# A change to a kernel

A Trainium2 kernel in Tile. Each change is traced through the code before it is run; then its result is given, and at the end why.

## The reference

~~~python
import numpy as np
import jax
import jax.numpy as jnp
def _softmax(x, axis=-1):
    return jax.nn.softmax(x, axis=axis)
def _gelu(x):
    return jax.nn.gelu(x, approximate=True)
def _silu(x):
    return jax.nn.silu(x)
def _sigmoid(x):
    return jax.nn.sigmoid(x)
def _layernorm(x, axis=-1, eps=1e-05):
    m = jnp.mean(x, axis=axis, keepdims=True)
    v = jnp.var(x, axis=axis, keepdims=True)
    return (x - m) / jnp.sqrt(v + eps)
def _scatter_add(tgt, idx, src, axis=0):
    return tgt.at[idx].add(src)
def _segment_sum(src, seg, n):
    return jax.ops.segment_sum(src, seg, n)
kernel_name = 'mk_adaln_ffn_d1_seqx_r4_a64aa8'
def setup_inputs(seed: int=0):
    np.random.seed(seed)
    _w = jnp.asarray
    def _rec_inputs():
        import jax
        import jax.numpy as jnp
        _rk = jax.random.key(seed)
        x = -0.000125 + 0.9999 * jax.random.normal(jax.random.fold_in(_rk, 1), (8, 256, 1024), jnp.float32)
        _lenS = 256 - jax.random.randint(jax.random.fold_in(_rk, 7), (8,), 0, max(1, 256 // 4) + 1, jnp.int32)
        _lenS2 = 256 - jax.random.randint(jax.random.fold_in(_rk, 8), (8,), 0, max(1, 256 // 4) + 1, jnp.int32)
        itok_B_3_7 = jax.random.randint(jax.random.fold_in(_rk, 11), (8,), 3, 8, jnp.int32)
        return (x, itok_B_3_7)
    x, itok_B_3_7 = _rec_inputs()
    def _L0_cond_setup():
        import jax, jax.numpy as jnp
        import numpy as np
        MAX_LORAS, OUT, IN = (8, 1024, 1024)
        B, S = (4, 512)
        key = jax.random.key(seed)
        k1, k2, k3 = jax.random.split(key, 3)
        x = jax.random.normal(k1, (B, S, IN), dtype=jnp.float32)
        weight = jax.random.normal(k2, (MAX_LORAS, OUT, IN), dtype=jnp.float32) * 0.02
        adapter_ids = jax.random.randint(k3, (B,), 0, MAX_LORAS, dtype=jnp.int32)
        return {'x': x, 'weight': weight, 'adapter_ids': adapter_ids}
    _L0_cond_all = _L0_cond_setup()
    _L0_cond_in = {k: v for k, v in _L0_cond_all.items() if k in ('weight',)}
    del _L0_cond_all
    def _L0_ffn_setup():
        import jax, jax.numpy as jnp
        import numpy as np
        HIDDEN = 1024
        MOE_INTER = 256
        SHARED_INTER = 1024
        NUM_EXPERTS = 16
        TOP_K = 2
        def _moe_forward(x, gate_w, w_gate_up, w_down, shared_w_gate_up, shared_w_down):
            orig_shape = x.shape
            x2 = x.reshape(-1, orig_shape[-1])
            gu_s = x2 @ shared_w_gate_up.T
            g_s, u_s = jnp.split(gu_s, 2, axis=-1)
            shared_out = jax.nn.silu(g_s) * u_s @ shared_w_down.T
            logits = x2 @ gate_w.T
            probs = jax.nn.softmax(logits, axis=-1)
            topk_vals, topk_idx = jax.lax.top_k(probs, TOP_K)
            topk_vals = topk_vals / jnp.sum(topk_vals, axis=-1, keepdims=True)
            combine = jnp.sum(jax.nn.one_hot(topk_idx, NUM_EXPERTS, dtype=x2.dtype) * topk_vals[..., None], axis=1)
            gu = jnp.einsum('th,eih->eti', x2, w_gate_up)
            g, u = jnp.split(gu, 2, axis=-1)
            act = jax.nn.silu(g) * u
            out_e = jnp.einsum('eti,ehi->eth', act, w_down)
            moe_out = jnp.einsum('eth,te->th', out_e, combine)
            return (moe_out + shared_out).reshape(orig_shape)
        key = jax.random.key(seed)
        ks = jax.random.split(key, 6)
        s = 0.02
        hidden_states = jax.random.normal(ks[0], (2, 512, HIDDEN), dtype=jnp.float32)
        gate_w = jax.random.normal(ks[1], (NUM_EXPERTS, HIDDEN), dtype=jnp.float32) * s
        w_gate_up = jax.random.normal(ks[2], (NUM_EXPERTS, 2 * MOE_INTER, HIDDEN), dtype=jnp.float32) * s
        w_down = jax.random.normal(ks[3], (NUM_EXPERTS, HIDDEN, MOE_INTER), dtype=jnp.float32) * s
        shared_w_gate_up = jax.random.normal(ks[4], (2 * SHARED_INTER, HIDDEN), dtype=jnp.float32) * s
        shared_w_down = jax.random.normal(ks[5], (HIDDEN, SHARED_INTER), dtype=jnp.float32) * s
        return {'hidden_states': hidden_states, 'gate_w': gate_w, 'w_gate_up': w_gate_up, 'w_down': w_down, 'shared_w_gate_up': shared_w_gate_up, 'shared_w_down': shared_w_down}
    _L0_ffn_all = _L0_ffn_setup()
    _L0_ffn_in = {k: v for k, v in _L0_ffn_all.items() if k in ('gate_w', 'w_gate_up', 'w_down', 'shared_w_gate_up', 'shared_w_down')}
    del _L0_ffn_all
    return {'x': x, 'itok_B_3_7': itok_B_3_7, 'L0_cond_weight': _L0_cond_in['weight'], 'L0_ffn_gate_w': _L0_ffn_in['gate_w'], 'L0_ffn_w_gate_up': _L0_ffn_in['w_gate_up'], 'L0_ffn_w_down': _L0_ffn_in['w_down'], 'L0_ffn_shared_w_gate_up': _L0_ffn_in['shared_w_gate_up'], 'L0_ffn_shared_w_down': _L0_ffn_in['shared_w_down']}
def reference(x, itok_B_3_7, L0_cond_weight, L0_ffn_gate_w, L0_ffn_w_gate_up, L0_ffn_w_down, L0_ffn_shared_w_gate_up, L0_ffn_shared_w_down):
    import jax
    import jax.numpy as jnp
    def _L0_cond_ref(x, weight, adapter_ids):
        import jax, jax.numpy as jnp
        import numpy as np
        MAX_LORAS, OUT, IN = (8, 1024, 1024)
        B, S = (4, 512)
        w = weight[adapter_ids]
        return jnp.einsum('bsi,boi->bso', x, w)
    def _L0_ffn_ref(hidden_states, gate_w, w_gate_up, w_down, shared_w_gate_up, shared_w_down):
        import jax, jax.numpy as jnp
        import numpy as np
        HIDDEN = 1024
        MOE_INTER = 256
        SHARED_INTER = 1024
        NUM_EXPERTS = 16
        TOP_K = 2
        def _moe_forward(x, gate_w, w_gate_up, w_down, shared_w_gate_up, shared_w_down):
            orig_shape = x.shape
            x2 = x.reshape(-1, orig_shape[-1])
            gu_s = x2 @ shared_w_gate_up.T
            g_s, u_s = jnp.split(gu_s, 2, axis=-1)
            shared_out = jax.nn.silu(g_s) * u_s @ shared_w_down.T
            logits = x2 @ gate_w.T
            probs = jax.nn.softmax(logits, axis=-1)
            topk_vals, topk_idx = jax.lax.top_k(probs, TOP_K)
            topk_vals = topk_vals / jnp.sum(topk_vals, axis=-1, keepdims=True)
            combine = jnp.sum(jax.nn.one_hot(topk_idx, NUM_EXPERTS, dtype=x2.dtype) * topk_vals[..., None], axis=1)
            gu = jnp.einsum('th,eih->eti', x2, w_gate_up)
            g, u = jnp.split(gu, 2, axis=-1)
            act = jax.nn.silu(g) * u
            out_e = jnp.einsum('eti,ehi->eth', act, w_down)
            moe_out = jnp.einsum('eth,te->th', out_e, combine)
            return (moe_out + shared_out).reshape(orig_shape)
        return _moe_forward(hidden_states, gate_w, w_gate_up, w_down, shared_w_gate_up, shared_w_down)
    x = x + _L0_ffn_ref(_L0_cond_ref(x, L0_cond_weight, itok_B_3_7), L0_ffn_gate_w, L0_ffn_w_gate_up, L0_ffn_w_down, L0_ffn_shared_w_gate_up, L0_ffn_shared_w_down)
    return x
_drawn_inputs = setup_inputs
def setup_inputs(seed=0):
    import zlib
    import numpy as np
    out = dict(_drawn_inputs(seed))
    spreads = {}
    factors = {'L0_ffn_gate_w': 2.98, 'L0_ffn_w_gate_up': 2.81, 'L0_ffn_w_down': 2.802}
    for name, (base, spread) in spreads.items():
        noise = np.random.default_rng([zlib.crc32(name.encode()), seed]).standard_normal(out[name].shape)
        drawn = base * np.exp(spread * noise) if base else spread * noise
        out[name] = jnp.asarray(drawn.astype(out[name].dtype))
    for name, factor in factors.items():
        out[name] = (out[name] * factor).astype(out[name].dtype)
    return out
~~~

## The kernel

This version passes the check below. Parts that the changes do not touch are left out, as marked.

~~~python
from contextlib import ExitStack, nullcontext
import concourse.bass as bass
import concourse.tile as tile
from concourse import mybir
from concourse.bass import ds
from concourse.masks import make_identity, make_upper_triangular
from concourse._compat import with_exitstack
F32 = mybir.dt.float32
FR = mybir.dt.float32r
BF = mybir.dt.bfloat16
I32 = mybir.dt.int32
AF = mybir.ActivationFunctionType
ALU = mybir.AluOpType
AX = mybir.AxisListType
P = 128
B, S, H = 8, 256, 1024
T = B * S
E, I, SI = 16, 256, 1024
NA = 8
NC = H // P
GN = 4
GT = T // GN
NB = GT // P
CAPS = (304, 296, 288, 288, 280, 280, 272, 272, 264, 264, 264, 256, 256, 256, 256, 256)
CAP = max(CAPS)
MAIN = 2 * P
ENTRIES = -(-CAP // 32) * 32
SLOTS = -(-(T + CAP) // ENTRIES) * ENTRIES
ROWS = [-(-cap // 32) * 32 for cap in CAPS]
ROW0 = [sum(ROWS[:n]) for n in range(E + 1)]
ZROW = ROW0[E]
PAD = 4 * T
@with_exitstack
def adapter_moe_kernel(ctx: ExitStack, tc: tile.TileContext, xT, x, itok, wc, gate, wgu, wd, sgu, sd, out):
    nc = tc.nc
    def pool(name, bufs, side="left"):
        p = tc.tile_pool(name=name, bufs=bufs, side=side, reuse_waits="tile")
        return p, p.__enter__()
    def close(*ps):
        for p in ps:
            p[0].__exit__(None, None, None)
    rpad = pool("rpad", 1, "right")
    rpad[1].tile([P, 120], F32, tag="rpad", name="rpad")
    cpool = ctx.enter_context(tc.tile_pool(name="cpool", bufs=1))
    wst = ctx.enter_context(tc.tile_pool(name="wst", bufs=4))
    whl = ctx.enter_context(tc.tile_pool(name="whl", bufs=5))
    ttp = ctx.enter_context(tc.tile_pool(name="ttp", bufs=1))
    mid = ctx.enter_context(tc.tile_pool(name="mid", bufs=2))
    sml = ctx.enter_context(tc.tile_pool(name="sml", bufs=2))
    lpad = ctx.enter_context(tc.tile_pool(name="lpad", bufs=1))
    lpad.tile([P, 48], F32, tag="lpad", name="lpad")
    pacc = ctx.enter_context(tc.tile_pool(name="pacc", bufs=1, space=bass.MemoryType.PSUM))
    psm = ctx.enter_context(tc.tile_pool(name="psm", bufs=1, space=bass.MemoryType.PSUM))
    dram = ctx.enter_context(tc.tile_pool(name="dram", bufs=1, space=bass.MemoryType.DRAM))
    y_d = dram.tile([T // P + 1, 4, P, 256], F32, tag="y_d", name="y_d")
    comb_d = dram.tile([T + P, E], F32, tag="comb_d", name="comb_d")
    tab_d = dram.tile([E * SLOTS, 2], I32, tag="tab_d", name="tab_d")
    os_d = dram.tile([ZROW + 16, H], F32, tag="os_d", name="os_d")
    xs_d = dram.tile([T, H], F32, tag="xs_d", name="xs_d")
    ss_d = dram.tile([4, 4, P, 1024], F32, tag="ss_d", name="ss_d")
    banks = [pacc.tile([P, 512], F32, tag=f"acc{k}", name=f"acc{k}") for k in range(7)]
    turn = [0]
    def bank():
        turn[0] += 1
        return banks[turn[0] % 7]
    last_cast, last_split, last_load = [None], [None], [None]
    in_order = [True]
    def split(hi, lo, src):
        last_cast[0] = nc.scalar.copy(hi, src).ins
        last_split[0] = nc.vector.tensor_tensor(lo, src, hi.bitcast(F32), op=ALU.subtract).ins
        return last_split[0]
    def held(*works):
        with tc.issue_after(last_split[0]):
            for work in works:
                work()
    last_product = [None]
    homes, loads, last_gather, marks = [whl], [0], [None], []
    between = []
    def load_first(xsrc, wsrc, staged):
        pieces = []
        for src, (stage, tag) in ((xsrc, staged), (wsrc, (wst, "wst"))):
            st = stage.tile([P, 1024], F32, tag=tag, name="st")
            loads[0] += 1
            pieces.append((src, st, homes[loads[0] % len(homes)].tile([P, 2, 1024], FR, tag="whl", name="hl")))
# ... lines 85 to 91 left out
    def load_w(src, staged=(wst, "wst")):
        st = staged[0].tile([P, 1024], F32, tag=staged[1], name="st")
        loads[0] += 1
        hl = homes[loads[0] % len(homes)].tile([P, 2, 1024], FR, tag="whl", name="hl")
        with tc.issue_after(last_load[0].ins) if in_order[0] else nullcontext():
            last_load[0] = nc.sync.dma_start(st, src)
        end = split(hl[:, 0, :], hl[:, 1, :], st)
        work = between.pop(0) if between else None
        if work:
            with tc.issue_after(end):
                work()
        return hl
    def after_loads(work):
        def later():
            with tc.issue_after(last_load[0].ins):
                work()
        return later
    def mm3(ps, lhs, rhs, first, last):
        nc.tensor.matmul(ps, lhs[0], rhs[0], start=first, stop=False)
        nc.tensor.matmul(ps, lhs[0], rhs[1], start=False, stop=False)
        last_product[0] = nc.tensor.matmul(ps, lhs[1], rhs[0], start=False, stop=last).ins
    cpool.tile([P, 96], F32, tag="cpad", name="cpad")
    gpk = cpool.tile([P, NC * 2 * E + P + 80], FR, tag="gpk", name="gpk")
    tri = cpool.tile([P, P], BF, tag="tri", name="tri")
    ones = cpool.tile([P, P], BF, tag="ones", name="ones")
    it_sb = cpool.tile([1, B], I32, tag="it_sb", name="it_sb")
    last_load[0] = nc.sync.dma_start(it_sb, itok)
    nc.gpsimd.memset(ones, 1.0)
    warm = psm.tile([P, 4, P], F32, tag="sm", name="warm")
    for k in range(16):
        nc.tensor.matmul(warm, ones, ones[:, :].rearrange("p (o n) -> p o n", o=1).to_broadcast([P, 4, P]), start=True, stop=True)
    cpool.tile([P, 80], F32, tag="cpad1", name="cpad1")
    ident = cpool.tile([P, 2 * E], F32, tag="ident", name="ident")
    tid = [cpool.tile([P, T // P, 2], I32, tag=f"tid{r}", name=f"tid{r}") for r in range(2)]
    rev = cpool.tile([P, NB, E], F32, tag="rev", name="rev")
    caps = cpool.tile([P, E], F32, tag="caps", name="caps")
    row0 = cpool.tile([P, E], F32, tag="row0", name="row0")
    oneh = [cpool.tile([P, T // P, E], BF, tag=f"oneh{r}", name=f"oneh{r}") for r in range(2)]
    ranks = [cpool.tile([P, T // P], F32, tag=f"ranks{r}", name=f"ranks{r}") for r in range(2)]
    places = [cpool.tile([P, T // P], I32, tag=f"places{r}", name=f"places{r}") for r in range(2)]
    s1i = cpool.tile([P, T // P], I32, tag="s1i", name="s1i")
    s2i = cpool.tile([P, T // P], I32, tag="s2i", name="s2i")
    c1, c2 = (t[:, :, 1:2].bitcast(F32).rearrange("p a o -> p (a o)") for t in tid)
    seg = cpool.tile([P, 1], F32, tag="seg", name="seg")
    msum = cpool.tile([P, E], BF, tag="msum", name="msum")
    cw = cpool.tile([P, 2, E], F32, tag="cw", name="cw")
    cwt = cpool.tile([P, ENTRIES // 32, 32], F32, tag="cwt", name="cwt")
    ix = cpool.tile([P, E, 10], I32, tag="ix", name="ix")
    def constants(ring):
# ... lines 141 to 143 left out
        tri_f = ring.tile([P, 1024], F32, tag="op", name="tri_f")
# ... lines 145 to 149 left out
        rt = ring.tile([P, 1024], I32, tag="op", name="rt")
# ... lines 151 to 160 left out
    def tables(ring):
        gst = ring.tile([P, 1024], F32, tag="op", name="gst")
        gv.append(gst[:, : NC * E].rearrange("p (c e) -> p c e", c=NC))
        nc.sync.dma_start(gv[0], gate)
        ti = ring.tile([P, 1024], I32, tag="op", name="ti")
        tw = ti[:, : 2 * E * SLOTS // P].rearrange("p (f o) -> p f o", o=2)
        nc.gpsimd.memset(tw[:, :, 0], PAD)
        nc.gpsimd.memset(tw[:, :, 1], 0)
        nc.sync.dma_start(tab_d.rearrange("(p f) o -> p f o", p=P), tw)
    def gate_operands():
        gs = gpk[:, : NC * 2 * E].rearrange("p (c l e) -> p l c e", c=NC, l=2)
        split(gs[:, 0], gs[:, 1], gv[0])
    def zeros(ys):
        zr = ys.tile([P, 1024], F32, tag="yr", name="zr")
        nc.gpsimd.memset(zr, 0.0)
        nc.gpsimd.dma_start(y_d[T // P].rearrange("a p f -> p a f"), zr[:, :].rearrange("p (a f) -> p a f", a=4))
        nc.gpsimd.dma_start(comb_d[T : T + P, :], zr[:, :E])
        nc.gpsimd.dma_start(os_d[ZROW : ZROW + 16, :], zr[:16, :])
    def transpose_to(dst, r, nt):
        nc.vector.transpose(
            dst.rearrange("p b (t i) -> p t b i", t=nt),
            r[:, : nt * 256].rearrange("p (t b j) -> p t b j", t=nt, b=NC),
        )
    tt = ttp.tile([P, 2, 1024], F32, tag="tt", name="tt")
    side = [0]
    def transposed(r, nt):
        side[0] ^= 1
        tv = tt[:, side[0], : NC * 32 * nt].rearrange("p (b n) -> p b n", b=NC)
        transpose_to(tv, r, nt)
        return tv
    def transpose_rows(yt, r, nt, n, off):
        tv = transposed(r, nt)
        split(yt[:, 0, :, off : off + n], yt[:, 1, :, off : off + n], tv[:, :, :n])
    def cond(b, rows, staged=(wst, "wst")):
        aid = []
        def weights(k):
            if not aid:
                aid.append(nc.values_load(it_sb[0:1, b : b + 1], engines=(mybir.EngineType.SP,), min_val=0, max_val=NA - 1))
            return wc[ds(aid[0], 1), k].rearrange("a p f -> p (a f)")
        if b == 0:
            x0, w0 = load_first(lambda: xT[b, :, 0, :], lambda: weights(0), staged)
            xt = [x0]
        else:
            xt, w0 = [load_w(xT[b, :, 0, :], staged)], None
        yrow = [rows.tile([P, 1024], F32, tag="yrow", name=f"yrow{k}") for k in range(2)]
        for h in range(2):
            ps = [bank() for k in range(2)]
            for q in range(4):
                if h == 0 and q == 2:
                    xt.append(load_w(xT[b, :, 1, :], staged))
                w = w0 if w0 and h == q == 0 else load_w(weights(h * 4 + q))
                for k in range(2):
# ... lines 213 to 226 left out
    def route_part(lp, n0, get, n, chunks=range(NC)):
        for c in chunks:
            for l in range(2):
                nc.tensor.matmul(
                    lp[:, n0 : n0 + n],
                    gpk[:, c * 2 * E : c * 2 * E + P],
                    get(c)[l],
                    start=(c == 0 and l == 0),
                    stop=(c == NC - 1 and l == 1),
                )
    def route(g, lp):
        ls = mid.tile([P, 512], F32, tag="mid", name="ls")
        nc.scalar.copy(ls[: 2 * E, :], lp[: 2 * E, :])
        lt = psm.tile([P, NB, 2 * E], F32, tag="sm", name="lt")
        for k in range(NB):
            nc.tensor.transpose(lt[:, k, :], ls[: 2 * E, k * P : (k + 1) * P], ident[: 2 * E, :])
        def t3(name):
            return sml.tile([P, NB, E], F32, tag=name, name=name, bufs=1)
        def t2(name, dt=F32):
            return sml.tile([P, NB], dt, tag=name, name=name, bufs=1)
        def bc(a):
            return a[:, :].rearrange("p (n o) -> p n o", o=1).to_broadcast([P, NB, E])
# ... lines 249 to 252 left out
        v.tensor_tensor(lg, lt[:, :, 0:E], lg, op=ALU.add)
        mx, sm, rs = t2("mx"), t2("sm_"), t2("rs")
        v.tensor_reduce(mx, lg, axis=AX.X, op=ALU.max)
        v.tensor_tensor(lg, lg, bc(mx), op=ALU.subtract)
        nc.scalar.activation(pr, lg, AF.Exp)
        v.tensor_reduce(sm, pr, axis=AX.X, op=ALU.add)
        v.reciprocal(rs, sm)
        v.tensor_tensor(pr, pr, bc(rs), op=ALU.mult)
        m, kk = [t2("m1"), t2("m2")], [t2("k1"), t2("k2")]
        for r in range(2):
# ... lines 263 to 280 left out
        mk = sml.tile([P, NB, E], BF, tag="mk", name="mk", bufs=1)
        v.tensor_tensor(mk, oh[0], oh[1], op=ALU.add)
        rk = psm.tile([P, NB, E], F32, tag="sm", name="rk")
# ... lines 284 to 312 left out
    def scatter(g):
        with tc.issue_after(last_rows[0]):
            scatter_now(g)
    def scatter_now(g):
        for r in range(2):
            for tb in range(g * NB, (g + 1) * NB):
                i = nc.gpsimd.indirect_dma_start(
                    out=tab_d[:, :],
                    out_offset=bass.IndirectOffsetOnAxis(ap=places[r][:, tb : tb + 1], axis=0),
                    in_=tid[r][:, tb, :],
                    in_offset=None,
                ).ins
                for j in marks:
                    tc.declare_no_dep(i, j, reason="different places")
                marks.append(i)
    last_rows = [None]
    def y_block(tb, ys):
        r = ys.tile([P, 1024], F32, tag="yr", name="yr")
        last_rows[0] = nc.gpsimd.dma_start(r, y_d[tb].rearrange("a (i t) f -> (a i) (t f)", t=4)).ins
        return r
    def operand_half(ring, src, k):
        op = ring.tile([P, 2, 2, 512], FR, tag="op", name="op")
        split(op[:, 0], op[:, 1], src[:, 2 * k : 2 * k + 2, :])
        return op
    def operand(ring, src):
        return [operand_half(ring, src, k) for k in range(2)]
    def chunk(ops, c):
        return [ops[c // 2][:, l, c % 2, :] for l in range(2)]
    lps = {}
    def half_works(g, k, src):
        t = []
        def operands():
            for q in range(2):
                rb = whl.tile([P, 2, 4, 2 * P], FR, tag="whl", name="rb")
                split(rb[:, 0], rb[:, 1], src[:, 4 * q : 4 * q + 4, :])
                t.append(rb)
        def products():
            if k == 0:
                lps[g] = logits()
            with tc.issue_after(last_product[0]):
                route_part(lps[g], k * 2 * P, lambda c: [t[c // 4][:, l, c % 4, :] for l in range(2)], 2 * P)
        return operands, products
    def half_steps(g, k, src):
        t = []
        def operands():
            t.append(whl.tile([P, 2, 4, 2 * P], FR, tag="whl", name="rb"))
            q = len(t) - 1
            split(t[q][:, 0], t[q][:, 1], src[:, 4 * q : 4 * q + 4, :])
        def products():
            q = len(t) - 1
            if k == q == 0:
                lps[g] = logits()
            with tc.issue_after(last_product[0]):
                route_part(lps[g], k * 2 * P, lambda c: [t[q][:, l, c % 4, :] for l in range(2)], 2 * P, range(4 * q, 4 * q + 4))
        return operands, both(products, operands), products
    def choices(g):
        return lambda: route(g, lps[g])
    def batch_rows(b, ys, dst):
        def work(r, k):
            return lambda: transpose_to(dst[:, :, k * P : (k + 1) * P], r, 4)
        return [work(y_block(2 * b + k, ys), k) for k in range(2)]
    def logits():
        return psm.tile([P, GT], F32, tag="sm", name="lp")
    def both(*works):
        def work():
            for w in works:
                w()
        return work
    class Up:
        def __init__(self, first, raw, X, S, G, ring, ys, g0):
            self.t1 = self.t4 = None
            self.first, self.raw, self.X, self.S, self.G, self.ring, self.ys, self.g0 = first, raw, X, S, G, ring, ys, g0
            if first:
                s, at = ([a[:, 2 * k : 2 * k + 2, :].rearrange("p a n -> p (a n)") for k in range(a.shape[1] // 2)] for a in (S, self.half(0, 0)))
                self.spare = [s, s, s[2:] + at, [s[3]] + at + [None]]
        def rows(self, n):
            for k in range(2):
                for work in batch_rows((self.g0 + n) * 2 + k, self.ys, self.place(n, k)):
                    work()
        def place(self, n, k):
            return self.raw[n][:, :, k * 2 * P : (k + 1) * 2 * P]
        def half(self, k, n):
            return self.raw[n][:, 4 * k : 4 * k + 4, :]
        def begin(self):
            both(*self.begin_work())()
        def begin_work(self):
            self.b11, self.b21 = [], []
            return [lambda t=t, r=r, k=k: t.append(operand_half(self.ring, self.half(r, 0), k)) for r, t in enumerate((self.b11, self.b21)) for k in range(2)]
        def sums_work(self):
            def work(a, b, c):
                return lambda: nc.vector.tensor_tensor(a, b, c, op=ALU.subtract)
            works = []
            for k in range(2):
                q = slice(2 * k, 2 * k + 2)
                b11, b12, b21, b22 = (self.half(r, n)[:, q, :] for r, n in ((0, 0), (0, 1), (1, 0), (1, 1)))
                t = self.S[:, q, :]
                works += [work(b12, b12, b11), work(t, b22, b12), work(b21, b21, t), work(b11, t, b11)]
            return [works[k] for k in (0, 4, 1, 2, 3, 5, 6, 7)]
        def sums_operands(self):
            self.t2 = operand(self.ring, self.S[:, 0:4, :])
            self.t3 = operand(self.ring, self.half(0, 0))
        def sums(self):
            for work in self.sums_work():
                work()
            self.sums_operands()
        def product(self, ps, w, m, ops, first):
            for c in range(4):
                lhs = [w[:, l, (4 * m + c) * P : (4 * m + c + 1) * P] for l in range(2)]
                rhs = chunk(ops, c)
                for i, (x, y) in enumerate(((0, 0), (0, 1), (1, 0))):
                    last_product[0] = nc.tensor.matmul(ps, lhs[x], rhs[y], start=(first and c == 0 and i == 0), stop=(c == 3 and i == 2), skip_group_check=True).ins
        def sums_fetch(self, u):
            a = self.spare[u]
            if a[3] is None:
                a[3] = wst.tile([P, 1024], F32, tag="wst", name="a22")
            for st, src in zip(a, ((0, 0), (1, 0), (0, 1), (1, 1))):
                nc.sync.dma_start(st, sgu[src[0], src[1], u])
        def sums_weights(self, u):
            a11, a21, a12, a22 = self.spare[u]
            def sum_to(i, a, b, c, op=ALU.subtract):
                nc.vector.tensor_tensor(a, b, c, op=op)
                nc.gpsimd.dma_start(ss_d[i, u], a)
            def one():
                sum_to(2, a11, a11, a21)
                sum_to(0, a21, a21, a22, ALU.add)
            def two():
                sum_to(1, a22, a22, a11)
                sum_to(3, a12, a12, a22)
            return one, two
        def sum_operand(self, st):
            hl = whl.tile([P, 2, 1024], FR, tag="whl", name="shl")
            split(hl[:, 0, :], hl[:, 1, :], st)
            return hl
        def stage_a(self, u):
            w1, w2 = load_w(sgu[0, 0, u]), load_w(sgu[0, 1, u])
            ps = [bank() for m in range(2)]
            for m in range(2):
                self.product(ps[m], w1, m, self.b11, True)
                nc.scalar.copy(self.X[:, 2 * u + m, :], ps[m])
            for m in range(2):
                self.product(ps[m], w2, m, self.b21, False)
                nc.scalar.activation(self.G[:, 2 * u + m, :], ps[m], AF.Silu)
        def seeded(self, u):
            ps = [bank() for m in range(2)]
            with tc.issue_after(last_cast[0]):
                for m in range(2):
                    nc.scalar.copy(ps[m], self.X[:, 2 * u + m, :])
            return ps
        def stage_b(self, u, made=False):
            if made:
                w1, w2 = (self.sum_operand(self.spare[u][k]) for k in (3, 0))
            else:
                w1, w2 = load_w(ss_d[1, u]), load_w(ss_d[2, u])
            ps = self.seeded(u)
            for m in range(2):
                self.product(ps[m], w1, m, self.t2, False)
                nc.scalar.copy(self.S[:, 2 * u + m, :], ps[m])
            for m in range(2):
                self.product(ps[m], w2, m, self.t3, False)
                nc.scalar.copy(self.X[:, 2 * u + m, :], ps[m])
        def operand_work(self, name, k, n):
            t = []
            setattr(self, name, t)
            return [lambda q=q: t.append(operand_half(self.ring, self.half(k, n), q)) for q in range(2)]
        def stage_c(self, u):
            if u == 0 and not self.t4:
                self.t4 = operand(self.ring, self.half(1, 0))
            w = load_w(sgu[1, 1, u])
            ps = self.seeded(u)
            for m in range(2):
                f = 2 * u + m
                self.product(ps[m], w, m, self.t4, False)
                nc.vector.tensor_tensor(self.G[:, f, :], self.G[:, f, :], ps[m], op=ALU.mult)
# ... lines 486 to 501 left out
        def end_d(self):
            u, ps, w = self.open
            for m in range(2):
                f = 2 * u + m
                self.product(ps[m], w, m, self.b22, False)
                nc.vector.tensor_tensor(self.S[:, f, :], ps[m], self.S[:, f, :], op=ALU.add)
                nc.scalar.activation(self.S[:, f, :], self.S[:, f, :], AF.Silu)
                nc.vector.tensor_tensor(self.S[:, f, :], self.S[:, f, :], self.X[:, f, :], op=ALU.mult)
    last_sum = [None]
    def down_quarter(ring, h, q):
        t = ring.tile([P, 2, 2, 512], FR, tag="op", name="ht")
        split(t[:, 0], t[:, 1], h[:, 2 * q : 2 * q + 2, :])
        return t
    def down_rows(g, ys, queue):
        acc = []
        def work():
            acc.extend(ys.tile([P, 1024], F32, tag=t, name="acc") for t in ("yr", "yrow") * 2)
            with tc.issue_after(last_load[0].ins if queue is nc.sync else last_cast[0]):
                for k in range(NB):
                    queue.dma_start(acc[k], x[g * GT + k * P : g * GT + (k + 1) * P, :])
        return acc, work
    def shared_down(g, h, ring, acc, dst):
        ht = None
        ts = [slice(g * GT + k * P, g * GT + (k + 1) * P) for k in range(NB)]
        for n in range(2):
            ps = [bank() for k in range(NB)]
            hs = slice(n * 512, (n + 1) * 512)
            if ht is None:
                ht = [down_quarter(ring, h, q) for q in range(4)]
            for q in range(4):
                w = load_w(sd[n, q])
                for k in range(NB):
                    for ci in range(2):
                        c = 2 * q + ci
                        mm3(
                            ps[k],
                            [ht[q][:, l, ci, k * P : (k + 1) * P] for l in range(2)],
                            [w[:, l, ci * 512 : (ci + 1) * 512] for l in range(2)],
                            c == 0,
                            c == NC - 1,
                        )
            for k in range(NB):
                last_sum[0] = nc.vector.tensor_tensor(acc[k][:, hs], ps[k], acc[k][:, hs], op=ALU.add).ins
                nc.sync.dma_start(dst[ts[k], hs], acc[k][:, hs])
    class DownPair:
        def __init__(self, h, raw):
            self.h = [[h[n][:, 4 * k : 4 * k + 4, :] for k in range(2)] for n in range(2)]
            self.r = [raw[n][:, 4 * k : 4 * k + 4, :] for n in range(2) for k in range(2)]
        def flat(self, k, t):
            return self.r[k][:, 2 * t : 2 * t + 2, :].rearrange("p a n -> p (a n)")
        def weights(self, k, n):
            return [load_w(sd[n, 2 * k + t]) for t in range(2)]
        def loaded(self, k, n, t):
            st = wst.tile([P, 1024], F32, tag="wst", name="st")
            with tc.issue_after(last_load[0].ins):
                last_load[0] = nc.sync.dma_start(st, sd[n, 2 * k + t])
            return st
        def fetch(self):
            for t in range(2):
                nc.sync.dma_start(self.flat(0, t), sd[0, t])
                nc.sync.dma_start(self.flat(1, t), sd[1, 2 + t])
        def t1(self, t):
            nc.vector.tensor_tensor(self.flat(0, t), self.loaded(0, 1, t), self.flat(0, t), op=ALU.subtract)
        def t2(self, t):
            nc.vector.tensor_tensor(self.flat(1, t), self.flat(1, t), self.flat(0, t), op=ALU.subtract)
        def s3(self, t):
            q = slice(2 * t, 2 * t + 2)
            nc.vector.tensor_tensor(self.r[2][:, q, :], self.h[0][0][:, q, :], self.h[1][0][:, q, :], op=ALU.subtract)
        def s12(self, t):
            q = slice(2 * t, 2 * t + 2)
            (a11, a12), (a21, a22) = self.h
            nc.vector.tensor_tensor(a21[:, q, :], a21[:, q, :], a22[:, q, :], op=ALU.add)
            nc.vector.tensor_tensor(self.r[3][:, q, :], a21[:, q, :], a11[:, q, :], op=ALU.subtract)
        def work(self, f):
            return [lambda t=t: f(t) for t in range(2)]
        def product(self, ps, ops, ws, first):
            for t in range(2):
                for k in range(NB):
# ... lines 580 to 591 left out
        def run(self, g, ring, acc, dst):
            (a11, a12), (a21, a22) = self.h
            r = self.r
            def made(st):
                hl = whl.tile([P, 2, 1024], FR, tag="whl", name="shl")
                split(hl[:, 0, :], hl[:, 1, :], st)
                return hl
            def banks4():
                return [bank() for k in range(NB)]
            def copies(to, ps):
                for k in range(NB):
                    nc.scalar.copy(to[:, k, :], ps[k])
            def add(n, m, a):
                hs = slice(m * 512, m * 512 + 512)
                for k in range(NB):
                    nc.vector.tensor_tensor(acc[n][k][:, hs], a[k], acc[n][k][:, hs], op=ALU.add)
            def store(n, m, queue):
                hs = slice(m * 512, m * 512 + 512)
                for k in range(NB):
                    r0 = (g + n) * GT + k * P
                    queue.dma_start(dst[r0 : r0 + P, hs], acc[n][k][:, hs])
            ps = banks4()
            self.product(ps, operand(ring, a11), self.weights(0, 0), True)
# ... lines 615 to 632 left out
            for t in range(2):
                x, y = self.loaded(1, 1, t), self.loaded(0, 1, t)
                held(lambda: nc.vector.tensor_tensor(x, x, y, op=ALU.subtract))
                w.append(made(x))
            self.product(ps, s3, w, False)
            copies(r[2], ps)
            ops = operand(ring, a22)
            w = []
            for t in range(2):
                x = self.loaded(1, 0, t)
                held(lambda: nc.vector.tensor_tensor(x, x, self.flat(1, t), op=ALU.subtract))
                w.append(made(x))
            self.product(ps, ops, w, False)
            s1 = operand(ring, a21)
# ... lines 647 to 660 left out
    def combine(pool, tbs, base):
        acc = [pool.tile([P, 1024], F32, tag="ca", name="ca") for tb in tbs]
        for a, tb in zip(acc, tbs):
            nc.gpsimd.dma_start(a, base[tb * P : (tb + 1) * P, :])
        for si in (s1i, s2i):
            for a, tb in zip(acc, tbs):
                nc.gpsimd.indirect_dma_start(
                    out=a,
# ... lines 669 to 674 left out
    def gather_rows(pg, ix, t0, nt):
        if nt == 4:
            r = pg.tile([P, 1024], F32, tag="yg", bufs=4, name="yg")
        else:
            r = pg.tile([P, 512], F32, tag="yl", name="yl", bufs=1)
# ... lines 680 to 687 left out
    def expert_id(n):
        return nc.values_load(order[0:1, n : n + 1], engines=(mybir.EngineType.SP,), min_val=0, max_val=E - 1)
    def up_psum(e, fi, yt, n):
        pp = []
        for j in range(2):
            w = load_w(wgu[ds(e, 1), 2 * j + fi].rearrange("a p f -> p (a f)"))
            ps = bank()
            for c in range(NC):
                mm3(
                    ps[:, :n],
                    [w[:, l, c * P : (c + 1) * P] for l in range(2)],
                    [yt[:, l, c, :n] for l in range(2)],
                    c == 0,
                    c == NC - 1,
                )
            pp.append(ps)
        s = mid.tile([P, 512], F32, tag="mid", name="s")
        nc.scalar.activation(s[:, :n], pp[0][:, :n], AF.Silu)
        nc.vector.tensor_tensor(s[:, :n], s[:, :n], pp[1][:, :n], op=ALU.mult)
        return s
    def load_wd(e):
        return [load_w(wd[ds(e, 1), fi].rearrange("a p f -> p (a f)")) for fi in range(2)]
    def expert_up(pg, n, yt):
        m = CAPS[n]
        at = pg.tile([P, 4 * CAP + 64], FR, tag="at", name="at", bufs=2)
        at = at[:, : 4 * m].rearrange("p (l f n) -> p l f n", l=2, f=2)
        e = expert_id(n)
        for fi in range(2):
            s = up_psum(e, fi, yt, m)
            split(at[:, 0, fi, :], at[:, 1, fi, :], s[:, :m])
        return at
    def expert_down(po, at, w, off, c=1.0):
        o = po.tile([P, 1024], F32, tag="o", bufs=3, name="o")
        for h in range(2):
            ps = bank()
            for fi in range(2):
                mm3(
                    ps,
                    [at[:, l, fi, off : off + P] for l in range(2)],
                    [w[fi][:, l, h * 512 : (h + 1) * 512] for l in range(2)],
                    fi == 0,
# ... lines 729 to 736 left out
        return o
    def expert_down_columns(n, at, w):
        m, rows, nt = CAPS[n], ROWS[n], ROWS[n] // 32
        ot, o = (r[:, :, :].rearrange("p c n -> p (c n)") for r in raw)
        ot = ot[:, : 8 * rows].rearrange("p (b t i) -> p b t i", b=8, i=32)
        o = o[:, : nt * 256].rearrange("p (t f) -> p t f", t=nt)
        for b in range(8):
            ps = bank()
            for fi in range(2):
                mm3(
                    ps[:, :m],
                    [w[fi][:, l, b * P : (b + 1) * P] for l in range(2)],
                    [at[:, l, fi, :] for l in range(2)],
                    fi == 0,
                    fi == 1,
# ... lines 752 to 755 left out
        def scaled(ts, end):
            def work():
                with tc.issue_after(last_cast[0]):
                    for t in range(nt)[ts]:
                        nc.scalar.activation(o[:, t], o[:, t], AF.Copy, scale=cwt[:, t, n : n + 1])
                if end:
                    store()
            return work
        def store():
            for a in range(4):
                nc.sync.dma_start(
                    os_d[ROW0[n] : ROW0[n] + rows, 256 * a : 256 * a + 256].rearrange("(t i) f -> i t f", i=32),
                    o[32 * a : 32 * a + 32],
                )
        between[:] = [None, None, None, scaled(slice(0, 3), False), scaled(slice(3, 6), False), scaled(slice(6, nt), True)]
    def segments(ix, ib):
        for a in range(4):
            nc.gpsimd.tensor_scalar(ix[32 * a : 32 * a + 32], ib, float(P * a), None, op0=ALU.add)
    def entries(pool, column):
        cr = pool.tile([P, ENTRIES, 2], F32, tag="cr", name="cr", bufs=1)
        ib = pool.tile([P, ENTRIES // 32, 32], F32, tag="ib", name="ib", bufs=1)
# ... lines 777 to 782 left out
        def places():
            nc.vector.transpose(ib, cr[:, :, 0].rearrange("p (t i) -> p t i", i=32))
            nc.vector.tensor_scalar(ix, ib.rearrange("p t n -> p n t")[:, :E, :].bitcast(I32), seg[:, 0:1], None, op0=ALU.add)
        def weights():
            nc.vector.transpose(cwt, cr[:, :, 1].rearrange("p (t i) -> p t i", i=32))
            ct = psm.tile([P, 2, E], F32, tag="sm", name="ct")
            with tc.issue_after(last_product[0]):
                for j in range(2):
                    nc.tensor.transpose(ct[:, j, :], cr[:E, j * P : (j + 1) * P, 1], ident[:E, :E])
            nc.vector.tensor_copy(cw, ct)
        return places, weights
    def expert_rows(pg, n):
        last = CAPS[n] - MAIN
        blocks = [(0, 4, P), (4, 4, P)] + ([(8, -(-last // 32), last)] if last else [])
        return [(gather_rows(pg, ix[:, n, :], t0, k), k, m) for t0, k, m in blocks]
    def expert_yt_work(where, rs):
        yt = where.tile([P, 2, NC, CAP], FR, tag="yte", name="yte", bufs=1)
        return yt, [lambda j=j, q=q: transpose_rows(yt, *q, j * P) for j, q in enumerate(rs)]
    def expert_yt(where, rs):
        yt, works = expert_yt_work(where, rs)
        for work in works:
            work()
        return yt
    def expert_out(po, n, at):
        w = load_wd(expert_id(n))
        if CAPS[n] > MAIN:
            expert_down_columns(n, at, w)
            return
        for j in range(2):
            (nc.gpsimd if n > 13 else nc.sync).dma_start(os_d[ROW0[n] + j * P : ROW0[n] + (j + 1) * P, :], expert_down(po, at, w, j * P, cw[:, j, n : n + 1]))
    pr = pool("pr", 1)
    raw = [pr[1].tile([P, NC, GT], F32, tag=f"raw{n}", name=f"raw{n}") for n in range(2)]
    px = pool("px", 1)
    X = px[1].tile([P, SI // P, GT], F32, tag="X", name="X")
# ... lines 817 to 819 left out
    G, S_ = (pg[1].tile([P, SI // P, GT], F32, tag=t, name=t) for t in ("G", "S"))
    py = pool("py", 2, "right")
# ... lines 822 to 825 left out
    def fetch_rows(b, dst):
        def work():
            rows[b] = batch_rows(b, ys, dst)
        return work
    def turned(b, k):
        return lambda: rows[b][k]()
    cond(0, ys, early)
    in_order[0] = False
    fetch_rows(0, up.place(0, 0))()
    held(lambda: constants(ring))
    cond(1, ys, early)
    between[:] = [turned(0, 0), None, both(turned(0, 1), fetch_rows(1, up.place(0, 1))), after_loads(lambda: tables(ring)), None, None, None, None, gate_operands]
    cond(2, ys)
    op = up.begin_work()
    between[:] = [turned(1, 0), None, both(turned(1, 1), fetch_rows(2, up.place(1, 0))), None, op[0], None, op[1], op[2], None, op[3]]
    cond(3, ys)
    after_loads(lambda: up.sums_fetch(0))()
    def first_choices():
        lp = logits()
        route_part(lp, 0, lambda c: chunk(up.b11 if c < 4 else up.b21, c % 4), GT)
        route(0, lp)
    h0, h1 = half_works(1, 0, up.place(1, 0)), half_works(1, 1, up.place(1, 1))
    ws = up.sums_weights(0)
    between[:] = [first_choices, both(turned(2, 0), turned(2, 1), fetch_rows(3, up.place(1, 1)))]
    up.stage_a(0)
    between[:] = [both(ws[0], h0[0]), both(ws[1], h0[1])]
    up.stage_a(1)
    after_loads(lambda: up.sums_fetch(1))()
    between[:] = [turned(3, 0), both(turned(3, 1), h1[0])]
    up.stage_a(2)
    zeros(ys)
    ws = up.sums_weights(1)
    w = up.sums_work()
    between[:] = [both(h1[1], ws[0]), both(ws[1], *w[:2])]
    up.stage_a(3)
    between[:] = [None] + w[2:4] + [None] + w[4:6] + [None] + w[6:8]
# ... lines 862 to 867 left out
    up.stage_b(0)
    after_loads(lambda: up.sums_fetch(2))()
    ws = up.sums_weights(2)
    between[:] = [ws[0], turned(4, 0)]
    up.stage_b(1)
    between[:] = [ws[1], turned(4, 1)]
    cond(5, ys)
    after_loads(lambda: up.sums_fetch(3))()
    between[:] = [h0[0]]
    up.stage_b(2)
# ... lines 878 to 898 left out
    up.stage_c(2)
    between[:] = [both(h0[1], *t1)]
    up.stage_c(3)
    between[:] = [h0[2]]
    up.stage_d(0)
    up.stage_d(1)
    between[:] = [turned(7, 0), both(turned(7, 1), h1[0])]
    up.stage_d(2)
    between[:] = [h1[1], both(h1[2], choices(3))]
    up.stage_d(3)
    scatter(3)
    close(px, pr)
    cp = psm.tile([P, E], F32, tag="sm", name="cp")
    nc.tensor.matmul(cp, ones, msum, start=True, stop=True)
    v = nc.vector
    def once(name, shape, dt=F32):
        return cpool.tile(shape, dt, tag=name, name=name)
    def by_row(a):
        return a.rearrange("p (a o) -> p a o", o=1).to_broadcast([P, E, E])
    def by_col(a):
        return a.rearrange("p (o a) -> p o a", o=1).to_broadcast([P, E, E])
    rev1 = rev[:, 0, :]
    cnt, pos, sq = once("cnt", [P, E]), once("pos", [P, E]), mid.tile([P, 2 * E, E], F32, tag="mid", name="sq")[:, :E, :]
# ... lines 922 to 950 left out
    for r, si in enumerate((s1i, s2i)):
# ... lines 952 to 954 left out
        v.tensor_tensor(lim, ranks[r], lim, op=ALU.is_lt)
        v.tensor_tensor(sq, oneh[r], by_col(pos[:, :]), op=ALU.mult)
        v.tensor_reduce(row, sq, axis=AX.X, op=ALU.add)
        v.tensor_tensor(row, row, ranks[r], op=ALU.add)
        v.tensor_tensor(row, row, lim, op=ALU.mult)
        v.tensor_scalar(si, row, float(ZROW), None, op0=ALU.add)
    pa = pool("pa", 1)
    pe = pool("pe", 1)
    places_of, weights_of = entries(pe[1], column)
    r0, rs = [], []
    def first_rows():
        places_of()
        r0.extend(expert_rows(pa[1], 0))
        rs.extend(expert_rows(pa[1], 1))
    def first_turned(j):
        def work():
            if not r0[3:]:
                r0.append(expert_yt_work(pa[1], r0[:3]))
            r0[3][1][j]()
        return work
    acc, x_rows = down_rows(0, ys, nc.sync)
    between[:] = [x_rows]
    shared_down(0, G, ring, acc, xs_d)
    acc, x_rows = down_rows(1, ys, nc.scalar)
    between[:] = [None, None, first_rows, x_rows, weights_of, first_turned(0), first_turned(1), first_turned(2)]
    shared_down(1, S_, ring, acc, xs_d)
    yt = r0[3][0]
    close(py, pg, po, pe)
    pr = pool("pr2", 1, "right")
    raw = [pr[1].tile([P, NC, GT], F32, tag=f"raw{n}", name=f"raw{n}") for n in range(2)]
    py = pool("py1", 1, "right")
    pw = pool("pw", 2, "right")
    pb = pool("pb", 1, "right")
    homes[:] = [whl] * 5 + [pw[1]] * 2
    with tc.issue_after(last_sum[0]):
        nxt = expert_yt(py[1], rs)
    up = Up(False, raw, None, None, None, None, None, 2)
    blocks = {}
    def block_rows(k, r):
        def work():
            nc.gpsimd.dma_start(r, y_d[2 * NB + k].rearrange("a (i t) f -> (a i) (t f)", t=4))
            blocks[k] = r
        return work
    def block(k):
        return lambda: transpose_to(up.place(k // 4, k // 2 % 2)[:, :, k % 2 * P : (k % 2 + 1) * P], blocks[k], 4)
    def spare():
        return pa[1].tile([P, 1024], F32, tag="yg", bufs=4, name="yr")
    at = expert_up(pb[1], 0, yt)
    for n in range(E):
        if n + 2 < E:
            rs = expert_rows(pa[1], n + 2)
        prev = at
        if n == 13:
            with tc.issue_after(last_gather[0].ins):
                for k in range(2):
                    block_rows(k, spare())()
            between[:] = [None, None, block(0), None, block(1)]
        if n == 14:
            for k in range(4):
                block_rows(k + 2, spare() if k < 2 else tt[:, k % 2, :])()
            between[:] = [None, None, block(2), block(3), both(block(4), block_rows(6, tt[:, 0, :])), both(block(5), block_rows(7, tt[:, 1, :]))]
        if n + 1 < E:
            at = expert_up(pb[1], n + 1, nxt)
        if n + 1 == E:
            close(pa)
            po = pool("po2", 4)
            ring = up.ring = po[1]
            op = up.begin_work()
            between[:] = [both(op[0], op[1]), op[2]]
        expert_out(pb[1], n, prev)
        if n + 2 < E:
            nxt = expert_yt((py if n % 2 else pa)[1], rs)
    homes[:] = [whl]
    close(pb, pw, py)
    px = pool("px2", 1)
    X = px[1].tile([P, SI // P, GT], F32, tag="X", name="X")
    pg = pool("pg2", 1, "right")
    G, S_ = (pg[1].tile([P, SI // P, GT], F32, tag=t, name=t) for t in ("G", "S"))
    pc = pool("pc", 4, "right")
    up.X, up.S, up.G = X, S_, G
    def fetch_block(k):
        acc, r1 = (pc[1].tile([P, 1024], F32, tag="ca", name="ca") for i in range(2))
        rows = acc, r1, tt[:, k % 2, :]
        for r, si in zip(rows[1:], (s1i, s2i)):
            nc.gpsimd.indirect_dma_start(
                out=r, out_offset=None, in_=os_d[:, :], in_offset=bass.IndirectOffsetOnAxis(ap=si[:, k : k + 1], axis=0)
            )
        nc.gpsimd.dma_start(acc, xs_d[k * P : (k + 1) * P, :])
        parts[k] = rows
    parts = {}
    def add_block(k):
        def work():
            acc, r1, r2 = parts[k]
            nc.vector.tensor_tensor(r1, r1, r2, op=ALU.add)
            nc.vector.tensor_tensor(acc, acc, r1, op=ALU.add)
            nc.gpsimd.dma_start(out[k * P : (k + 1) * P, :], acc)
            if k + 2 < 2 * NB:
                fetch_block(k + 2)
        return work
    between[:] = [op[3], block(6)]
    up.stage_a(0)
    fetch_block(0)
    w = up.sums_work()
    between[:] = [both(block(7), lambda: fetch_block(1), w[0]), w[1]]
    up.stage_a(1)
    between[:] = w[2:4]
    up.stage_a(2)
    between[:] = [both(*w[4:6]), add_block(0)]
    up.stage_a(3)
    held(*w[6:])
# ... lines 1065 to 1075 left out
    w1, w2 = down.work(down.t1), down.work(down.t2)
    between[:] = [both(add_block(6), w1[0])]
    up.stage_c(3)
    held(w1[1])
# ... lines 1080 to 1089 left out
    close(pd, pc, pg, pr, po)
    pa = pool("pa2", 1)
    def rest(n, i):
        e = expert_id(n)
        base = e * SLOTS + i * P + CAPS[n]
        ixr = sml.tile([P, 1], I32, tag="ixr", name="ixr", bufs=1)
        ibr = sml.tile([32, 4], I32, tag="ibr", name="ibr", bufs=1)
        ixs = sml.tile([P, 4], I32, tag="ixs", name="ixs", bufs=1)
# ... lines 1098 to 1100 left out
        tf = sml.tile([P, 1], F32, tag="tf", name="tf", bufs=1)
        tk = sml.tile([P, 1], I32, tag="tk", name="tk", bufs=1)
# ... lines 1103 to 1105 left out
        tq = sml.tile([P, 1], F32, tag="tq_", name="tq_", bufs=1)
        nc.vector.scalar_tensor_tensor(tq, tf, -4.0 * P, ixr[:, 0:1], op0=ALU.mult, op1=ALU.add)
        ti = sml.tile([P, 1], F32, tag="ti_", name="ti_", bufs=1)
# ... lines 1109 to 1114 left out
        yt = pa[1].tile([P, 2, NC, P], FR, tag="ytr", name="ytr")
        transpose_rows(yt, gather_rows(pa[1], ixs, 0, 4), 4, P, 0)
        at = pa[1].tile([P, 2, 2, P], FR, tag="at", name="atr")
        for fi in range(2):
            s = up_psum(e, fi, yt, P)
            split(at[:, 0, fi, :], at[:, 1, fi, :], s[:, :P])
        o = expert_down(pa[1], at, load_wd(e), 0)
        cx = sml.tile([P, E], F32, tag="cx", name="cx")
        nc.gpsimd.indirect_dma_start(
            out=cx, out_offset=None, in_=comb_d[:, :], in_offset=bass.IndirectOffsetOnAxis(ap=tk[:, 0:1], axis=0)
        )
        cv = sml.tile([P, 1], F32, tag="cv", name="cv", bufs=1)
        nc.vector.tensor_tensor(cx, cx, perm[:, n, :], op=ALU.mult)
        nc.vector.tensor_reduce(cv, cx, axis=AX.X, op=ALU.add)
        r = pa[1].tile([P, 1024], F32, tag="rr", name="rr")
# ... lines 1130 to 1139 left out
    with tc.If(some > 0):
        for n in range(E):
            nb = nc.values_load(nbi[0:1, n : n + 1], min_val=0, max_val=(T - CAPS[n] + P - 1) // P)
            with tc.For_i(0, nb) as i:
                rest(n, i)
    close(pa, rpad)
_OUT = (T, H)
def kernel(x, itok_B_3_7, L0_cond_weight, L0_ffn_gate_w, L0_ffn_w_gate_up, L0_ffn_w_down, L0_ffn_shared_w_gate_up, L0_ffn_shared_w_down):
# ... lines 1148 to 1163 left out
    args = [nc.dram_tensor(n, a.shape, mybir.dt.from_np(a.dtype), kind="ExternalInput").ap() for n, a in arrays.items()]
    o = nc.dram_tensor("out", _OUT, F32, kind="ExternalOutput").ap()
# ... lines 1166 to 1170 left out
~~~

## The check

Each version is built for the chip and then run in the instruction-level simulator with its race detector on. The run must end, and the outputs must be finite and agree with the reference within bounds. A version can fail by a data race, a semaphore race, a deadlock, NaN or inf, wrong values, a read of memory that it has not written, or a refusal by the build. The simulator fills memory that was never written with NaN and refuses most reads of bytes that still belong to an earlier tile. Tile gives a tile its slot at its first write; tiles of one tag take their slots in the order in which the code first writes them, while other ready work may be reordered; a deadlock over slots is found when the kernel is built.

## Change 1, to the kernel above

~~~diff
--- before.py
+++ after.py
@@ -24,6 +24,7 @@
 CAPS = (304, 296, 288, 288, 280, 280, 272, 272, 264, 264, 264, 256, 256, 256, 256, 256)
 CAP = max(CAPS)
 MAIN = 2 * P
+SEQ = (11, 0, 1, 12, 2, 3, 4, 5, 6, 7, 8, 9, 10, 13, 14, 15)
 ENTRIES = -(-CAP // 32) * 32
 SLOTS = -(-(T + CAP) // ENTRIES) * ENTRIES
 ROWS = [-(-cap // 32) * 32 for cap in CAPS]
@@ -964,21 +965,17 @@
     r0, rs = [], []
     def first_rows():
         places_of()
-        r0.extend(expert_rows(pa[1], 0))
-        rs.extend(expert_rows(pa[1], 1))
+        r0.extend(expert_yt_work(pa[1], expert_rows(pa[1], SEQ[0])))
+        rs.extend(expert_rows(pa[1], SEQ[1]))
     def first_turned(j):
-        def work():
-            if not r0[3:]:
-                r0.append(expert_yt_work(pa[1], r0[:3]))
-            r0[3][1][j]()
-        return work
+        return lambda: r0[1][j]()
     acc, x_rows = down_rows(0, ys, nc.sync)
     between[:] = [x_rows]
     shared_down(0, G, ring, acc, xs_d)
     acc, x_rows = down_rows(1, ys, nc.scalar)
-    between[:] = [None, None, first_rows, x_rows, weights_of, first_turned(0), first_turned(1), first_turned(2)]
+    between[:] = [None, None, first_rows, x_rows, weights_of, None, first_turned(0), first_turned(1)]
     shared_down(1, S_, ring, acc, xs_d)
-    yt = r0[3][0]
+    yt = r0[0]
     close(py, pg, po, pe)
     pr = pool("pr2", 1, "right")
     raw = [pr[1].tile([P, NC, GT], F32, tag=f"raw{n}", name=f"raw{n}") for n in range(2)]
@@ -999,10 +996,10 @@
         return lambda: transpose_to(up.place(k // 4, k // 2 % 2)[:, :, k % 2 * P : (k % 2 + 1) * P], blocks[k], 4)
     def spare():
         return pa[1].tile([P, 1024], F32, tag="yg", bufs=4, name="yr")
-    at = expert_up(pb[1], 0, yt)
+    at = expert_up(pb[1], SEQ[0], yt)
     for n in range(E):
         if n + 2 < E:
-            rs = expert_rows(pa[1], n + 2)
+            rs = expert_rows(pa[1], SEQ[n + 2])
         prev = at
         if n == 13:
             with tc.issue_after(last_gather[0].ins):
@@ -1014,14 +1011,14 @@
                 block_rows(k + 2, spare() if k < 2 else tt[:, k % 2, :])()
             between[:] = [None, None, block(2), block(3), both(block(4), block_rows(6, tt[:, 0, :])), both(block(5), block_rows(7, tt[:, 1, :]))]
         if n + 1 < E:
-            at = expert_up(pb[1], n + 1, nxt)
+            at = expert_up(pb[1], SEQ[n + 1], nxt)
         if n + 1 == E:
             close(pa)
             po = pool("po2", 4)
             ring = up.ring = po[1]
             op = up.begin_work()
             between[:] = [both(op[0], op[1]), op[2]]
-        expert_out(pb[1], n, prev)
+        expert_out(pb[1], SEQ[n], prev)
         if n + 2 < E:
             nxt = expert_yt((py if n % 2 else pa)[1], rs)
     homes[:] = [whl]
~~~

### Trace

1. The diff, hunk by hunk.
- Hunk 1 adds `SEQ`, a permutation of 0..15: positions 0..3 hold 11, 0, 1, 12, positions 4..12 hold 2..10, and positions 13..15 hold 13, 14, 15.
- Hunk 2 makes `first_rows` build the transposed tile of `SEQ[0]` and gather the rows of `SEQ[1]` (tags `yg`, `yl`, `yte` in `pa`). `first_turned` becomes a plain lambda, the `between` list keeps 8 entries with two turned works, and `yt = r0[0]`.
- Hunk 3 makes the prologue `expert_up` and the gathers use `SEQ`.
- Hunk 4 makes `expert_up` and `expert_out` use `SEQ[n+1]` and `SEQ[n]`. The tests `n == 13`, `n == 14`, `n % 2` stay on the position.

2. Is `SEQ` complete? The entries are 11, 0, 1, 12, 2, 3, 4, 5, 6, 7, 8, 9, 10, 13, 14, 15: sixteen, each once. Rows in `os_d`, `ix[:, n, :]`, `cw[:, j, n : n + 1]` and `expert_id(n)` are all indexed by the rank passed in, so one argument selects matching places. `for n in range(E)` in the `tc.If` tail uses ranks and is not affected. This closes.

3. First rows. `CAPS[11]` is 256, so `last` is 0 and `expert_rows(pa[1], 11)` returns two blocks, both from tag `yg`. `expert_yt_work` returns `yt, [works]`, so `r0` becomes the tile and a list of two works; `r0[1][j]()` for j = 0, 1 is in range. Then `expert_rows(pa[1], 0)` takes two more `yg` and one `yl`. That is 4 of 4 `yg` and 1 of 1 `yl`. No gather has to wait here for a slot.

4. Does `yt` hold all that is read? The works write columns 0..127 and 128..255 of `yte`. `expert_up(pb[1], 11, yt)` uses m = 256 and reads `yt[:, l, c, :256]`. Both halves are written in `shared_down(1, ...)`: it does 2 x 4 = 8 `load_w` calls, and entries 6 and 7 pop on loads 7 and 8. `first_rows` popped at load 3, before them. `weights_of` at load 5 does not depend on the turned works. This closes by `between[:] = [None, None, first_rows, x_rows, weights_of, None, first_turned(0), first_turned(1)]`.

5. Slots in the first trips. `nxt = expert_yt(py[1], rs)` transposes expert 0's rows, freeing its `yg` pair and `yl`. Trip n = 0 gathers `SEQ[2]` = 1: two `yg` (those of expert 11, already turned) and `yl` (of expert 0, already turned). The `yte` tile alternates between `pa` and `py` by position as before: position 2 goes to `pa` after `expert_up` of position 0 has been written into the program. No cycle shows. The body of `gather_rows` is partly left out, but its tile lines are printed.

6. The queue `between`. `expert_down_columns` ends with `between[:] = [None, None, None, scaled(slice(0, 3), False), scaled(slice(3, 6), False), scaled(slice(6, nt), True)]`. Those works scale the rows and, in the last one, call `store()`, the only printed writer of `os_d[ROW0[n] : ROW0[n] + rows, ...]` for a rank with a tail. They run only when `load_w` pops them: six loads are needed after the list is set. One trip gives 4 loads in `expert_up` (fi and j, two each) and 2 in `load_wd`, six in all, so the whole list drains before the next `expert_down_columns` sets it again. Question: does every list get its six loads?

7. Early trips by hand. n = 0 puts out expert 11 (256, no list). n = 1 puts out expert 0: list set after `load_wd`. n = 2: `expert_up` of 12 pops 4, `load_wd` for expert 1 pops 2, list empty, then expert 1 sets it. n = 3: `expert_up` of 2 pops 4, and `load_wd` for expert 12 pops 2, so expert 1 is stored. Expert 12 takes the row path and leaves the list empty. n = 4 puts out expert 2 and sets a new one. These are sound.

8. Late trips by hand. n = 12 puts out `SEQ[12]` = 10. `CAPS[10]` is 264, above `MAIN` = 256, so `expert_down_columns(10, ...)` sets the six entries. After it in that trip comes only `nxt = expert_yt(...)`, which calls no `load_w`. Trip n = 13 begins with `expert_rows(pa[1], 15)`, then `if n == 13:` runs `between[:] = [None, None, block(0), None, block(1)]`. That slice assignment replaces the whole list before any load has popped an entry. The three `scaled` works of expert 10, and its `store()`, are discarded.

9. Was that so before the change? There expert 10 stood at n = 10. Trip n = 11 popped all six (four in `expert_up(12)`, two in `load_wd` of 11), with n = 12 to spare before the assignment at n = 13. So the position of the last tailed expert is the altered fact.

10. Which bytes are missing? `ROWS` is 320, 320, then nine of 288. `ROW0[10]` = 640 + 8 x 288 = 2944, and its 288 rows end at 3232. Of `os_d`, `zeros` writes only `os_d[ZROW : ZROW + 16, :]`, with `ZROW` = 3232 + 5 x 256 = 4512. The else path writes ranks 11..15 only. The left-out lines 752 to 755 stand before the assignment; the store is in the printed `store()`. Rows 2944..3231 therefore have no printed writer.

11. Who reads them? `fetch_block` gathers `os_d` rows through `s1i` and `s2i`, computed for every token whose rank is below its cap. With 2048 tokens and two choices over 16 experts, rank 10 has on the order of 256 tokens. Their rows are gathered, then `add_block` adds `r1`, `r2` and `acc` and stores to `out`. The DRAM tile was never written there, and the simulator fills it with NaN, so NaN is in the gathered rows. It is an ordinary DRAM tile and its bytes belonged to no earlier tile, so a refusal for stale ownership does not apply.

12. Remaining places. `raw` is written by expert 10's columns at n = 12 and by `block(0)` at n = 13; Tile orders accesses to one tile, and with `scaled` gone there is less to order. `nc.gpsimd if n > 13` still selects ranks 14 and 15, which remain at positions 14 and 15. The spare `yg` tiles at n = 13 and 14 follow the same number of gathers (two per trip for ranks 13, 14, 15). No new operand or space growth appears: tile shapes use maxima such as `CAP`.

13. Weighing. One certain fault remains: the list set at position 12 is overwritten at position 13, so expert 10's outputs are never stored, on every schedule. Nothing found earlier would stop the build or the run. The forecast is NaN in the gathered rows; a report as a read of unwritten memory is the nearer alternative.

Verdict before the run: it produces NaN or inf (chance of passing: 3 in 100).

### Result

The version produced NaN or inf.

~~~text
NonfiniteError: os_d_92 has 8192 nan elements, 6.25% of the runs that the gather moves
~~~

## Trying a fix

Step 8 found it: rank 10's three `scaled` works are overwritten at `n == 13`. The 8192 NaN elements of `os_d` are 8 rows of 1024, 6.25% of a 128-row gather. Carrying those works through position 13's six loads keeps `SEQ` whole.

~~~diff
--- before.py
+++ after.py
@@ -1006,5 +1006,5 @@
                 for k in range(2):
                     block_rows(k, spare())()
-            between[:] = [None, None, block(0), None, block(1)]
+            between[:] = [None, None, block(0), between[3], both(between[4], block(1)), between[5]]
         if n == 14:
             for k in range(4):
~~~

The right side reads rank 10's full list before replacing it. Four loads in `expert_up` and two in `load_wd` pop all six entries, so `store()` runs before position 14 sets its list. `block(0)` and `block(1)` write `raw[0]`; the scaled rows lie in `raw[1]`, first reused by `block(4)`, which Tile makes wait. No tile is added. The remaining risk is a left-out dependence or a second fault hidden by the NaN. Chance of passing: 88 in 100.

The patched version passed the check.

The pass confirms that carrying rank 10's works through position 13 closes the fault; the patched version was not run on a chip. The patch cures it and gives up no part of `SEQ`. It is tied to this order: `between[3]` to `between[5]` exist only while position 12 holds a rank with a tail. The assignment at `n == 14` would likewise discard such works if position 13 held one.

## Why change 1 failed

The rule that decides the case comes from the code: a work left in `between` runs only when `load_w` pops it, and a slice assignment discards what remains.

The same assignment stands in the passing kernel. What protected it there was distance: the last rank with a tail was put out at position 10, and position 11's six loads drained its list two positions before the assignment.

A chip (not run) would be harmed: by the code, those rows would hold whatever DRAM held, and would be added into `out`.

The trace in hindsight. The forecast was right, by the real cause. Step 8 decided it, step 9 showed why the old order was safe, and step 10 found the unwritten rows; all three hold.

Recounted: `ROW0[10]` = 640 + 8 x 288 = 2944, `ZROW` = 3232 + 5 x 256 = 4512, eight loads in `shared_down`, six per trip up to position 14 (the last trip has only the two of `load_wd`).

Step 11 rested on left-out lines for `lim` and on an average for expert 10's tokens; the result confirms that such rows are gathered. It also settles step 13's doubt: the report is NaN, not a read of unwritten memory. Steps 3 to 5, on slots, fit the pass of the patched version, which leaves the order of those early positions as the change set it.

To carry over. When a change reorders work whose stores are deferred to a list drained by later loads, count the drains between each filling of the list and the next assignment to it, above all where that assignment is tied to a fixed loop position.
